# A change to a kernel

A Trainium2 kernel in raw Bass. Each change is traced through the code before it is run; then its result is given, and at the end why.

## The inputs

From the reference program:

~~~python
kernel_name = 'mk_audio_tower_d2_tok_audfeat256_r4_2e3963'
~~~

The reference program's inputs, by name, type and shape:

~~~text
x: float32 [128, 256, 64]
L0_tok_w: float32 [5, 1, 64]
L0_tok_b: float32 [64]
L0_tok_gamma: float32 [64]
L0_tok_beta: float32 [64]
L0_tok_alpha: float32 [64]
L0_attn_W: float32 [64, 64]
L0_ffn_Wq_pk: float32 [64, 512]
L0_ffn_pk_keys: float32 [2, 64, 8, 32]
L0_ffn_Wq: float32 [64, 512]
L0_ffn_keys_table: float32 [32768, 64]
L0_ffn_values_table: float32 [32768, 64]
L0_ffn_Wo: float32 [512, 64]
L1_attn_Wqkv: float32 [64, 192]
L1_attn_Wout: float32 [64, 64]
L1_attn_bout: float32 [64]
L1_attn_gamma: float32 [64]
L1_attn_beta: float32 [64]
L1_ffn_gamma: float32 [64]
L1_ffn_beta: float32 [64]
L1_ffn_Wr: float32 [64, 8]
L1_ffn_br: float32 [8]
L1_ffn_W1: float32 [8, 64, 128]
L1_ffn_b1: float32 [8, 128]
L1_ffn_W2: float32 [8, 128, 64]
L1_ffn_b2: float32 [8, 64]
~~~

## The kernel

This version passes the check below. Parts that the changes do not touch are left out, as marked.

~~~python
from collections import namedtuple
from contextlib import ExitStack
import numpy as np
import concourse.bass as bass
from concourse import mybir
F32 = mybir.dt.float32
F16 = mybir.dt.float16
BF16 = mybir.dt.bfloat16
U32 = mybir.dt.uint32
I32 = mybir.dt.int32
ALU = mybir.AluOpType
ACT = mybir.ActivationFunctionType
AX = mybir.AxisListType
B, T_IN, C = 128, 256, 64
TAPS, STRIDE = 5, 2
T = T_IN // STRIDE
PAIRS = B // 2
HEADS, SIDES, SUBKEYS, DKEY = 8, 2, 64, 32
GROUPS = SIDES * HEADS
TOPK = 16
KV = 2 * C
E, HID = 8, 128
L1_HEADS = 8
NEG = -3.0e38
FLOOR = -1000.0
CHOSEN = float(np.exp(16.5))
EPS_TOK, EPS = 1e-3, 1e-5
Q_SCALE = C ** -0.5
DENSE = 6
GATHERED = HEADS - DENSE
PICKS = GATHERED * TOPK
CHUNKS = SUBKEYS * SUBKEYS // 128
BEATS = DENSE * CHUNKS
HALF = SUBKEYS // 2
LAYOUTS = 4
MAP_OF = (1, 4, 3, 2)
PER_LAYOUT = CHUNKS // LAYOUTS
QUAD = 4
QUADS = BEATS // QUAD
TAB_RING = 4
EW_RING = 12
PS_RING = 3
MASK_AT = 1.5
LAG = 9
RING = 4
MOV_RING = 2 + DENSE % 2
HALF_TABLE = SUBKEYS * SUBKEYS // 2
SEGMENTS = []
# ... lines 49 to 53 left out
CAND = _off
CANDP = CAND + CAND % 4
ROWS = {}
# ... lines 57 to 62 left out
ROW_WORDS = _at
Pair = namedtuple("Pair", "n half par")
def spread(first, last, hops):
    hops = [(hop.split(":") + ["1"])[:2] for hop in hops.split()]
    shares = [float(share) for _, share in hops]
    return {name: first + (last - first) * sum(shares[:k]) / sum(shares[:-1]) for k, (name, _) in enumerate(hops)}
TAIL_END = LAG + 6
SELECT_AT = 6
UNITS_END = SELECT_AT + 0.4 * BEATS
SELECT_END = CHUNKS * (DENSE - 1) + 4
SELECT_US = 66.0
UNIT_US = 9.35
def at_select(us):
    if us < 4 * UNIT_US:
        return SELECT_AT + (UNITS_END - SELECT_AT) * us / (4 * UNIT_US)
    return UNITS_END + (SELECT_END - UNITS_END) * (us - 4 * UNIT_US) / (SELECT_US - 4 * UNIT_US)
def at_unit(u, us):
    return at_select(UNIT_US * u + us)
FRONT = spread(at_unit(3, 0) + 2, BEATS - 2,
               "xin_tr:3 x2t:3 conv:8 stats:6 mean:6 dev:20 var:16 root1:4 h0:8 root2:3 xh1:4 gram:2 gram_copy:2 "
               "attn_m:2 attn_m_copy:2 attn0:2 h1:4 root3:3 xh2:4 xh2_tr")
def at_prep(d, beat):
    return CHUNKS * ((d - 1) % DENSE) + LAG + beat
FILLS = ((0, 1), (1, 3), (3, 5))
FILL_AT = (0.25, 6.25, 8.25)
FIRST_FILL_AT = (5.25, 8.25, 10.25)
def at_fill(d, part):
    return at_prep(d, (FILL_AT if d > 0 else FIRST_FILL_AT)[part])
EARLY = {"queries": 1, "q_copy": 2.4}
BACK = spread(TAIL_END + 1, BEATS - 5,
# ... lines 93 to 96 left out
SUMS_AT = SELECT_END + 0.5
GATHER_AT = SUMS_AT + 7 - BEATS
GATHER_STEP = (BEATS - 28) / (2 * GATHERED * TOPK)
def mov_slot(d):
    return 2 if DENSE % 2 and d == DENSE - 1 else d % 2
def at_weigh(m, part):
    return at_gather(m + 1, 0) + 5 + 0.72 * TOPK * GATHER_STEP * part / 4
def at_gather(m, k):
    return GATHER_AT + GATHER_STEP * (TOPK * m + k)
def at_add(m):
    return SUMS_AT + 7.5 * m
def after_dense(d):
    ready = CHUNKS * (d + 1) + LAG
    return ready + 0.7, ready + 3.25
BANK_ORDER = [k for _, k in sorted([(after_dense(d)[1] % BEATS, ("dense", d)) for d in range(DENSE)]
                                   + [(at_fill(d, i), ("map", 3 * d + i))
                                      for d in range(DENSE) for i in range(3)])]
def bank_use(pair, kind, k):
    at = BANK_ORDER.index((kind, k))
    period = pair.n + (kind == "dense" and k == DENSE - 1) - (kind == "map" and k < 3)
    before = 2 + len(BANK_ORDER) * period + at
    if not isinstance(period, int):
        return before
    if period < 0:
        return k
    if period == 0:
        return before + (at <= BANK_ORDER.index(("dense", DENSE - 1)))
    if period == PAIRS - 1:
        return before - sum(BANK_ORDER.index(("map", i)) < at for i in range(3))
    return 2 + len(BANK_ORDER) * period - 3 if period == PAIRS else before
def interleave(*chains):
    due = [[next(chain, None), chain] for chain in chains]
    while True:
        left = [d for d in due if d[0] is not None]
        if not left:
            return
        nearest = min(left, key=lambda d: d[0])
        nearest[0] = next(nearest[1], None)
def over_pairs(eng, front, select, prep, tail, back, weigh, sums, dense):
    def period(own, before, ahead, later):
        chains = []
        if before is not None:
            chains.append(tail(before))
        if own is not None:
            chains.append(prep(own))
        if before is not None:
            chains.append(back(before))
        if ahead is not None:
            chains.append(select(ahead))
        if later is not None:
            chains.append(front(later))
        if own is not None:
            chains += [weigh(own), sums(own), dense(own)]
        interleave(*chains)
    def numbered(n):
        return Pair(n, n // 2, n % 2) if 0 <= n < PAIRS else None
    interleave(front(numbered(0)))
    interleave(select(numbered(0)), front(numbered(1)))
    period(numbered(0), None, numbered(1), numbered(2))
    with eng.Fori(0, (PAIRS - 4) // 4) as it:
        for q in range(4):
            period(*(Pair(4 * it + q + k, 2 * it + (q + k) // 2, (q + k) % 2) for k in (1, 0, 2, 3)))
    for n in range(PAIRS - 3, PAIRS + 1):
        period(numbered(n), numbered(n - 1), numbered(n + 1), numbered(n + 2))
def positive(value):
    return not isinstance(value, int) or value > 0
def build(nc, x, rows, conv_m, attn_w_src, wqpk_t, keys_t, wq, table, wo, wqkv, wout, wr, w1, b1_t, w2, dense_t, out):
    ctx = ExitStack()
    def sb(name, shape, dt=F32):
        return ctx.enter_context(nc.sbuf_tensor(name, shape, dt))
    def sem(name):
        return ctx.enter_context(nc.semaphore(name))
    def psum(name, shape):
        return ctx.enter_context(nc.psum_tensor(name, shape, F32))
# ... lines 171 to 184 left out
    eps_ln = sb("eps_ln", [T, 1])
    rank_sel = sb("rank_sel", [128, CHUNKS, 128], F16)
    piece_sel = sb("piece_sel", [128, PER_LAYOUT, 128], F16)
    conv_sb = sb("conv_sb", [128, 3, C])
    attn_w = sb("attn_w", [128, 128])
    score_w = sb("score_w", [128, GROUPS * SUBKEYS])
    wq_sb = sb("wq_sb", [128, HEADS * C])
# ... lines 192 to 198 left out
    def rc(name):
        a, b = ROWS[name]
        return row[:, a:b]
    def rc2(name):
        return rc(name)[:, None, :].to_broadcast([T, 2, C])
# ... lines 204 to 253 left out
    rank_hot = [sb(f"rank_hot{p}", [T, TOPK, SIDES, SUBKEYS], F16) for p in range(2)]
    mov = [sb(f"mov{d}", [128, 1 + LAYOUTS, 2 * T], F16) for d in range(MOV_RING)]
    tab = sb("tab", [128, TAB_RING, QUAD, KV])
    ew = sb("ew", [128, EW_RING, 4 * T])
    dense_t_sb = sb("dense_t_sb", [128, 2 * T])
    gath = sb("gath", [T, RING, TOPK, KV])
    wqpk_sb = gath[0:DKEY, 0, :, :]
# ... lines 261 to 307 left out
    y_e = attn_o[:, :, :, :].rearrange("t p a b -> t p (a b)").rearrange("t p (e c) -> t p e c", e=E)
    y_sum = z
    h_out = [sb(f"h_out{p}", [T, 2, C]) for p in range(2)]
    p_s = [psum(f"p_s{k}", [128, 512]) for k in range(PS_RING)]
    p_g = psum("p_g", [128, 512])
    p_d = psum("p_d", [128, 512])
    p_f = psum("p_f", [128, 512])
# ... lines 315 to 317 left out
    pool_ones = sem("pool_ones")
    pool_consts = sem("pool_consts")
# ... lines 320 to 352 left out
    bank_free = sem("bank_free")
    pieces_ready = sem("pieces_ready")
    ranks_ready = sem("ranks_ready")
    map_tr = sem("map_tr")
    tab_loaded = [sem(f"tab_loaded{k}") for k in range(TAB_RING)]
    pair_mm = sem("pair_mm")
    dense_e_ready = sem("dense_e_ready")
    dense_w_ready = sem("dense_w_ready")
    quad_done = sem("quad_done")
    dense_out_ready = sem("dense_out_ready")
    dense_tr = sem("dense_tr")
    q_mm = sem("q_mm")
# ... lines 365 to 404 left out
    out_done = [sem(f"out_done{p}") for p in range(2)]
    waits_passed = sem("waits_passed")
    N_CONST_DMAS = 14
    BUILT = 10
    POOL_CONSTS = 14
    def hold(eng, s, value):
        eng.wait_ge(s, value)
        eng.sem_inc(waits_passed, 1)
    x_pairs = x.rearrange("(n p) (t k) c -> n t p (k c)", p=2, k=2)
    out_pairs = out.rearrange("(n p) t c -> n t p c", p=2)
    def of_pair(pairs, n):
        return pairs[n] if isinstance(n, int) else pairs[bass.ds(n, 1)].rearrange("o t p j -> (o t) p j")
    block = ctx.enter_context(nc.Block())
    @block.sync
    def _(sp):
        for dst, src in ((row[:, :], rows), (attn_w[:, :], attn_w_src), (wqpk_sb, wqpk_t), (keys_sb, keys_t),
                         (conv_sb[:, :, :], conv_m), (wq_sb[:, :], wq), (wo_sb[:, :, :], wo),
                         (wqkv_sb[:, :, :], wqkv), (wout_sb[:, :, :], wout), (wr_sb[:, :], wr),
                         (w1_sb[:, :, :], w1)):
            sp.dma_start(dst, src).then_inc(consts_loaded, 16)
        def load(pair):
            if positive(pair.n - 1 if isinstance(pair.n, int) else pair.n):
                hold(sp, xin_tr, pair.n - 1)
            sp.dma_start(xin[pair.par][:, :, :], of_pair(x_pairs, pair.n)).then_inc(x_loaded[pair.par], 16)
        def tables(pair):
            for u in range(QUADS):
                d, q = divmod(u, CHUNKS // QUAD)
                free = QUADS * pair.n + u - TAB_RING + 1
                if positive(free):
                    hold(sp, quad_done, free)
                sp.dma_start(tab[:, u % TAB_RING, :, :], dense_t[d, :, QUAD * q:QUAD * q + QUAD, :]
                             ).then_inc(tab_loaded[u % TAB_RING], 16)
        def store(pair):
            hold(sp, out_ready, pair.n + 1)
            sp.dma_start(of_pair(out_pairs, pair.n), h_out[pair.par][:, :, :]).then_inc(out_done[pair.par], 16)
        load(Pair(0, 0, 0))
        load(Pair(1, 0, 1))
        load(Pair(2, 1, 0))
        tables(Pair(0, 0, 0))
        with sp.Fori(0, (PAIRS - 4) // 2) as it:
            for q in range(2):
                load(Pair(2 * it + q + 3, it + q + 1, 1 - q))
                tables(Pair(2 * it + q + 1, it + q, 1 - q))
                store(Pair(2 * it + q, it, q))
        load(Pair(PAIRS - 1, (PAIRS - 1) // 2, 1))
        for n in range(PAIRS - 3, PAIRS):
            tables(Pair(n, n // 2, n % 2))
            store(Pair(n - 1, (n - 1) // 2, (n - 1) % 2))
        store(Pair(PAIRS - 1, (PAIRS - 1) // 2, 1))
        for p in range(2):
            sp.wait_ge(out_done[p], 16 * (PAIRS // 2) + 16)
    @block.gpsimd
    def _(pool):
        G = nc.gpsimd
        G.memset(ident[:, :], 0.0).then_inc(pool_ones, 1)
        G.memset(causal[:, :], 0.0).then_inc(pool_ones, 1)
        G.memset(blocks[:, :], 1.0).then_inc(pool_ones, 1)
        G.memset(mean_w[:, :], 1.0 / 128).then_inc(pool_ones, 1)
        G.memset(x2t[:, :, :].rearrange("q p t -> q (p t)"), 0.0).then_inc(pool_ones, 1)
        G.memset(attn_m[:, :], 0.0).then_inc(pool_ones, 1)
        G.memset(cand_i[:, :, :].rearrange("t g c -> t (g c)"), 0.0).then_inc(pool_ones, 1)
        G.memset(eps_tok[:, :], EPS_TOK).then_inc(pool_ones, 1)
        G.memset(rank_sel[:, :, :].rearrange("k c m -> k (c m)"), 1.0).then_inc(pool_ones, 1)
        G.memset(piece_sel[:, :, :].rearrange("k c m -> k (c m)"), 1.0).then_inc(pool_ones, 1)
        pool.wait_ge(pool_ones, BUILT)
        G.affine_select(out=ident[:, :], in_=ident[:, :], pattern=[[-1, 128]], compare_op=ALU.not_equal,
                        fill=1.0, base=0, channel_multiplier=1).then_inc(pool_consts, 1)
        G.affine_select(out=causal[:, :], in_=causal[:, :], pattern=[[-1, T]], compare_op=ALU.is_ge,
                        fill=NEG, base=0, channel_multiplier=1).then_inc(pool_consts, 1)
        b8 = blocks[:, :].rearrange("r (g j) -> r g j", g=2 * L1_HEADS)
        G.affine_select(out=b8, in_=b8, pattern=[[-8, 2 * L1_HEADS], [0, 8]], compare_op=ALU.is_ge,
                        fill=0.0, base=0, channel_multiplier=1).then_inc(pool_consts, 1)
        pool.wait_ge(pool_consts, 3)
        G.affine_select(out=b8, in_=b8, pattern=[[8, 2 * L1_HEADS], [0, 8]], compare_op=ALU.is_ge,
                        fill=0.0, base=7, channel_multiplier=-1).then_inc(pool_consts, 1)
        G.iota(iota_k[:, :], pattern=[[1, SUBKEYS]], base=0, channel_multiplier=0,
               allow_small_or_imprecise_dtypes=True).then_inc(pool_consts, 1)
        G.iota(iota_c[:, :], pattern=[[1, CANDP]], base=0, channel_multiplier=0,
               allow_small_or_imprecise_dtypes=True).then_inc(pool_consts, 1)
        G.iota(iota_e[:, :], pattern=[[1, E]], base=0, channel_multiplier=0,
               allow_small_or_imprecise_dtypes=True).then_inc(pool_consts, 1)
        G.iota(table_base[:, :], pattern=[[2 * HALF_TABLE, GATHERED]], base=HALF_TABLE, channel_multiplier=0,
               allow_small_or_imprecise_dtypes=True).then_inc(pool_consts, 1)
        G.iota(rank_left[:, :], pattern=[[-1, TOPK]], base=TOPK, channel_multiplier=0,
               allow_small_or_imprecise_dtypes=True).then_inc(pool_consts, 1)
        G.memset(eps_ln[:, :], EPS).then_inc(pool_consts, 1)
        pool.wait_ge(pool_consts, 10)
        G.tensor_copy(ident_bf[:, :], ident[:, :]).then_inc(pool_consts, 1)
        G.tensor_copy(ident_h[:, :], ident[:, :]).then_inc(pool_consts, 1)
        b4 = blocks[:, :].rearrange("r (p g j) -> r p g j", p=2, g=L1_HEADS)
        G.tensor_tensor(head_of[:, :], b4[:, 0, :, 0], b4[:, 1, :, 0], ALU.add).then_inc(pool_ones, 1)
        pool.wait_ge(pool_consts, 12)
        pool.wait_ge(pool_ones, BUILT + 1)
        for h1 in range(2):
            for h0 in range(2):
                first = PER_LAYOUT * (2 * h1 + h0)
                side0 = rank_sel[0:SUBKEYS, first:first + PER_LAYOUT, :].rearrange("k c (l i) -> k (c l) i", i=HALF)
                G.affine_select(out=side0, in_=side0, pattern=[[0, HALF], [-1, HALF]], compare_op=ALU.is_equal,
                                fill=0.0, base=-HALF * h0, channel_multiplier=1).then_inc(pool_ones, 1)
        pool.wait_ge(pool_ones, BUILT + 5)
        for h1 in range(2):
            for h0 in range(2):
                first = PER_LAYOUT * (2 * h1 + h0)
                side1 = rank_sel[SUBKEYS:128, first:first + PER_LAYOUT, :].rearrange("k c (l i) -> k (c l) i", i=HALF)
                G.affine_select(out=side1, in_=side1, pattern=[[-1, HALF], [0, HALF]], compare_op=ALU.is_equal,
                                fill=0.0, base=-HALF * h1, channel_multiplier=1).then_inc(pool_ones, 1)
        pool.wait_ge(pool_ones, BUILT + 9)
        for part in range(4):
            rows_of = piece_sel[HALF * part:HALF * part + HALF, :, :].rearrange("k c (l i) -> k (c l) i", i=HALF)
            G.affine_select(out=rows_of, in_=rows_of, pattern=[[-(part // 2), HALF], [part // 2 - 1, HALF]],
                            compare_op=ALU.is_equal, fill=0.0, base=0, channel_multiplier=1).then_inc(pool_ones, 1)
            pool.wait_ge(pool_ones, BUILT + 10 + part)
        pool.wait_ge(consts_loaded, 16 * N_CONST_DMAS)
        G.affine_select(out=attn_w[:, :], in_=attn_w[:, :], pattern=[[1, 128]], compare_op=ALU.is_gt,
                        fill=0.0, base=0, channel_multiplier=-1).then_inc(pool_consts, 1)
        pool.sem_inc(pool_consts, 1)
        def gather(pair):
            for m in range(2 * GATHERED):
                p, h = divmod(m, GATHERED)
                if h == 0:
                    yield at_gather(m, 0) - 0.2
                    hold(pool, idx_ready, 2 * pair.n + p + 1)
                if positive(2 * GATHERED * pair.n + m - RING + 1):
                    yield at_gather(m, 0) - 0.1
                    hold(pool, summed, 2 * GATHERED * pair.n + m - RING + 1)
                slot = (2 * GATHERED * pair.par + m) % RING
                for k in range(TOPK):
                    yield at_gather(m, k)
                    at = TOPK * h + k
                    beat = BEATS * pair.n + int(at_gather(m, k))
                    if not isinstance(beat, int) or beat > 0:
                        hold(pool, pair_mm, beat)
                    G.indirect_dma_start(
                        out=gath[:, slot, k, :], out_offset=None, in_=table[:, :],
                        in_offset=bass.IndirectOffsetOnAxis(ap=idx[pair.par][:, p, at:at + 1], axis=0),
                    ).then_inc(gathered[pair.par][m], 16)
        def add_up(pair, m):
            p, h = divmod(m, GATHERED)
            slot = (2 * GATHERED * pair.par + m) % RING
            head = 2 * GATHERED * pair.n + m
            hold(pool, scaled, head + 1)
            for i, half in enumerate((8, 4, 2)):
                if i > 0:
                    hold(pool, halved, 3 * head + i)
                G.tensor_tensor(gath[:, slot, 0:half, :], gath[:, slot, 0:half, :], gath[:, slot, half:2 * half, :],
                                ALU.add).then_inc(halved, 1)
            hold(pool, halved, 3 * head + 3)
            G.tensor_tensor(kv[pair.par][:, p, :, h, :], gath[:, slot, 0, :].rearrange("t (s c) -> t s c", s=2),
                            gath[:, slot, 1, :].rearrange("t (s c) -> t s c", s=2), ALU.add).then_inc(summed, 1)
        def sums(pair):
            for m in range(2 * GATHERED):
                yield at_add(m) - BEATS
                beat = BEATS * pair.n + int(at_add(m))
                hold(pool, pair_mm, beat)
                add_up(pair, m)
        interleave(gather(Pair(0, 0, 0)))
        with pool.Fori(0, PAIRS // 2 - 1) as it:
# ... lines 562 to 564 left out
        last = Pair(PAIRS - 1, (PAIRS - 1) // 2, 1)
# ... lines 566 to 568 left out
    def _(dve):
        V = nc.vector
        V_sync = dve.drain
        def newton(var, eps, r0, tmp, dst):
            V.scalar_tensor_tensor(tmp[:, 0, :], var, eps, r0[:, :], ALU.add, ALU.mult)
            V_sync()
            V.scalar_tensor_tensor(tmp[:, 1, :], tmp[:, 0, :], -0.5, r0[:, :], ALU.mult, ALU.mult)
            V_sync()
            V.scalar_tensor_tensor(dst[:, :], tmp[:, 1, :], 1.5, r0[:, :], ALU.add, ALU.mult)
            V_sync()
        def stats(src, stats6, mv, ready):
            for p in range(2):
                V.bn_stats(stats6[:, p, :], src[:, p, :])
            V_sync()
            for p in range(2):
                last = V.bn_aggr(mv[:, p, :], stats6[:, p, :])
            last.then_inc(ready, 1)
            V_sync()
        def normalise(dst, src, mv, rstd):
            for p in range(2):
                last = V.tensor_scalar(dst[:, p, :], src[:, p, :], mv[:, p, 0:1], rstd[:, p:p + 1],
                                       ALU.subtract, ALU.mult)
            return last
# ... lines 592 to 798 left out
        def prepare(pair, d):
            hots = [rank_hot[p][:, :, :, :].rearrange("t r s (c i) -> t r s c i", i=2) for p in range(2)]
            for p in range(2):
                yield at_fill(d, 0) + 2 * p - 10.2
                if p == 0 and positive(3 * DENSE * pair.n + 3 * d - 2):
                    dve.wait_ge(map_tr, 3 * DENSE * pair.n + 3 * d - 2)
                shape = [T, TOPK * SIDES, SUBKEYS // 2, 2]
                V.tensor_tensor(hots[p].rearrange("t r s c i -> t (r s) c i"),
                                iota_k[:, :].rearrange("t (c i) -> t c i", i=2)[:, None, :, :].to_broadcast(shape),
                                rank_key[:, DENSE * p + d, :, :, :].rearrange("t r s i -> t (r s) i")[:, :, None, :]
                                .to_broadcast(shape), ALU.is_equal)
            V_sync()
            for p in range(2):
                yield at_fill(d, 0) + p - 6.2
                V.tensor_tensor(hots[p][:, :, 0, :, :], hots[p][:, :, 0, :, :],
                                rank_val[:, DENSE * p + d, :, None, :].to_broadcast([T, TOPK, SUBKEYS // 2, 2]),
                                ALU.mult).then_inc(ranks_ready, 1)
        def prep(pair):
            for d in range(1, DENSE):
                yield from prepare(pair, d)
        def mask(pair, c):
            dve.wait_ge(dense_e_ready, BEATS * pair.n + c + 1)
            four = ew[:, (c - 3) % EW_RING:(c - 3) % EW_RING + 4, :]
            V.scalar_tensor_tensor(four[:, :, 2 * T:4 * T], four[:, :, 0:2 * T], CHOSEN, four[:, :, 2 * T:4 * T],
                                   ALU.is_gt, ALU.mult).then_inc(dense_w_ready, 1)
        def dense(pair):
            for c in range(3, BEATS, 4):
                if c + MASK_AT < BEATS:
                    yield c + MASK_AT
                    mask(pair, c)
        def tail(pair):
            for c in range(3, BEATS, 4):
                if c + MASK_AT >= BEATS:
                    yield c + MASK_AT - BEATS
                    mask(pair, c)
        def nothing(pair):
            return iter(())
        def back(pair):
            done = pair.n
            count = pair.n + 1
            def attention(p):
# ... lines 840 to 849 left out
                V.tensor_tensor(attn_o[:, p, :, :].rearrange("t a b -> t (a b)").rearrange("t (h d) -> t h d", h=HEADS),
                                px[:, p, :].rearrange("t (h d) -> t h d", h=HEADS),
                                row_inv[:, :, None].to_broadcast([T, HEADS, C]), ALU.mult).then_inc(attn_o_ready, 1)
            yield from attention(0)
            yield from attention(1)
# ... lines 855 to 961 left out
        dve.wait_ge(consts_loaded, 16 * N_CONST_DMAS)
        dve.wait_ge(pool_consts, POOL_CONSTS)
        dve.sem_inc(y_taken, 1)
        V.reciprocal(rank_inv[:, :], rank_left[:, :])
        V_sync()
        over_pairs(dve, front, select, prep, tail, back, nothing, nothing, dense)
    @block.scalar
    def _(act):
        A = nc.scalar
# ... lines 971 to 975 left out
        A.preload_act_table_set("natural_log_exp_and_others")
        act.wait_ge(pool_consts, POOL_CONSTS)
        for r in range(TOPK):
            A.activation(ident_rank[:, r, :], ident[:, :], ACT.Copy, scale=float(TOPK - r))
# ... lines 980 to 982 left out
        last.then_inc(score_ready, 1)
        def root(var, log, rstd0, ready, bias, scale=1.0):
            A.activation(log[:, :], var, ACT.Ln, bias=bias[:, 0:1], scale=scale)
            act.drain()
            A.activation(rstd0[:, :], log[:, :], ACT.Exp, scale=-0.5).then_inc(ready, 1)
# ... lines 988 to 1008 left out
        def select(pair):
            count = pair.n + 1
            yield EARLY["q_copy"] + 0.8
            act.wait_ge(xh2_tr, count)
            A.copy(xh2_t[pair.par][:, :], p_f[:, 0:128]).then_inc(xh2_t_ready, 1)
            for u in range(4):
                yield at_unit(u, 0) - (0.8 if u == 0 else 2.4)
                act.wait_ge(sim_mm, 4 * pair.n + u + 1)
                A.copy(sim[:, u, :, :].rearrange("t h k -> t (h k)"), p_f[:, :]).then_inc(sim_ready, 1)
            yield at_select(48.5)
            act.wait_ge(fin_d_ready, count)
            A.activation(fin_e[:, :, :], fin_d[:, :, :], ACT.Exp).then_inc(fin_e_ready, 1)
            yield max(at_select(49.0), BACK["root1"] + 1)
            A.copy(h1[pair.par][:, :, :], h1_new[:, :, :]).then_inc(h1_kept, 1)
            yield from prepare(pair, 0)
        def prepare(pair, d):
            for part, (first, last) in enumerate(FILLS):
                yield at_fill(d, part) + (2.15 if part == 0 else 1.15)
                act.wait_ge(map_tr, 3 * DENSE * pair.n + 3 * d + part + 1)
                A.copy(mov[mov_slot(d)][:, first:last, :].rearrange("q a t -> q (a t)"),
                       p_g[:, 0:2 * T * (last - first)]).then_inc(bank_free, 1)
        def prep(pair):
            for d in range(1, DENSE):
                yield from prepare(pair, d)
        def exponent(pair, c):
            act.wait_ge(pair_mm, BEATS * pair.n + c + 1)
            A.activation(ew[:, c % EW_RING, :], p_s[c % PS_RING][:, :], ACT.Exp).then_inc(dense_e_ready, 1)
        def empty(pair, d):
            act.wait_ge(quad_done, QUADS * pair.n + CHUNKS // QUAD * (d + 1))
            A.copy(dense_t_sb[:, :], p_d[:, 0:2 * T]).then_inc(dense_out_ready, 1)
        def keep_dense(pair, d):
            act.wait_ge(dense_tr, DENSE * pair.n + d + 1)
            for p in range(2):
                g = HEADS * p + GATHERED + d
                last = A.activation(kv[pair.par][:, p, :, GATHERED + d, :],
                                    p_g[:, 128 * p:128 * p + 128].rearrange("t (s c) -> t s c", s=2), ACT.Copy,
                                    scale=fin_r[pair.par][:, g:g + 1])
            last.then_inc(bank_free, 1)
        def dense(pair):
            for c in range(BEATS - 1):
                if c > LAG and (c - LAG) % CHUNKS == 0:
                    yield after_dense((c - LAG) // CHUNKS - 1)[0]
                    empty(pair, (c - LAG) // CHUNKS - 1)
                yield c + 1
                exponent(pair, c)
        def tail(pair):
            yield 0
            exponent(pair, BEATS - 1)
            yield after_dense(DENSE - 1)[0] - BEATS
            empty(pair, DENSE - 1)
            yield after_dense(DENSE - 1)[1] + 1.15 - BEATS
            keep_dense(pair, DENSE - 1)
# ... lines 1061 to 1074 left out
        def sums(pair):
            for kind, k in BANK_ORDER:
                if kind == "dense" and k < DENSE - 1:
                    yield after_dense(k)[1] + 1.15
                    keep_dense(pair, k)
# ... lines 1080 to 1154 left out
    def _(pe):
        M = nc.tensor.matmul
        TR = nc.tensor.transpose
# ... lines 1158 to 1164 left out
        def lanes(p):
            return slice(C * p, C * p + C)
# ... lines 1167 to 1216 left out
        def prepare(pair, d):
            def fill(part):
                use = bank_use(pair, "map", 3 * d + part)
                if positive(use):
                    hold(pe, bank_free, use)
            for p in range(2):
                yield at_fill(d, 0) + p
                if p == 0:
                    fill(0)
                hold(pe, ranks_ready, 2 * DENSE * pair.n + 2 * d + p + 1)
                for r in range(TOPK):
                    last = M(p_g[:, T * p:T * p + T], rank_hot[p][:, r, :, :].rearrange("t s i -> t (s i)"),
                             ident_rank[:, r, :], start=(r == 0), stop=(r == TOPK - 1))
            last.then_inc(map_tr, 1)
            yield at_fill(d, 1)
            if d == 0:
                hold(pe, pieces_ready, pair.n + 1)
            fill(1)
            for half in range(2):
                for p in range(2):
                    at = 2 * T * half + T * p
                    last = M(p_g[:, at:at + T], pieces[pair.par][:, p, d, half, :, :, :].rearrange("t s w i -> t (s w i)"),
                             ident_h[:, :], start=True, stop=True)
            last.then_inc(map_tr, 1)
            yield at_fill(d, 2)
            fill(2)
            for half in range(2):
                for p in range(2):
                    at = 2 * T * half + T * p
                    for s in range(SIDES):
                        last = M(p_g[64 * s:64 * s + 64, at:at + T],
                                 pieces[pair.par][:, p, d, (half + s) % 2, s, :, :].rearrange("t w i -> t (w i)"),
                                 ident_h[:, :], start=True, stop=True)
            last.then_inc(map_tr, 1)
        def prep(pair):
            for d in range(1, DENSE):
                yield from prepare(pair, d)
        def pair_sums(pair, c):
            d = c // CHUNKS
            if c % CHUNKS == 0:
                hold(pe, bank_free, bank_use(pair, "map", 3 * d + 2) + 1)
            last_user = c - PS_RING if c >= PS_RING else max(k for k in range(BEATS) if k % PS_RING == c) - BEATS
            if positive(BEATS * pair.n + last_user + 1):
                hold(pe, dense_e_ready, BEATS * pair.n + last_user + 1)
            bank = p_s[c % PS_RING]
            layout, k = divmod(c % CHUNKS, PER_LAYOUT)
            M(bank[:, 0:2 * T], rank_sel[:, c % CHUNKS, :], mov[mov_slot(d)][:, 0, :], start=True, stop=True)
            M(bank[:, 2 * T:4 * T], piece_sel[:, k, :], mov[mov_slot(d)][:, MAP_OF[layout], :], start=True, stop=True
              ).then_inc(pair_mm, 1)
        def product(pair, c):
            d, k = divmod(c, CHUNKS)
            u, i = divmod(c, QUAD)
            hold(pe, dense_w_ready, BEATS // 4 * pair.n + c // 4 + 1)
            if i == 0:
                hold(pe, tab_loaded[u % TAB_RING], 16 * (QUADS // TAB_RING) * pair.n + 16 * (u // TAB_RING) + 16)
            if k == 0 and positive(DENSE * pair.n + d):
                hold(pe, dense_out_ready, DENSE * pair.n + d)
            last = M(p_d[:, 0:2 * T], tab[:, u % TAB_RING, i, :], ew[:, c % EW_RING, 2 * T:4 * T],
                     start=(k == 0), stop=(k == CHUNKS - 1))
            if i == QUAD - 1:
                last.then_inc(quad_done, 1)
        def cross(pair, d):
            hold(pe, dense_out_ready, DENSE * pair.n + d + 1)
            hold(pe, bank_free, bank_use(pair, "dense", d))
            for p in range(2):
                last = TR(p_g[:, 128 * p:128 * p + 128], dense_t_sb[:, T * p:T * p + T], ident[:, :])
            last.then_inc(dense_tr, 1)
        def dense(pair):
            for c in range(BEATS):
                yield c
                pair_sums(pair, c)
                yield c + 0.5
                if c >= LAG:
                    product(pair, c - LAG)
        def tail(pair):
            for c in range(BEATS - LAG, BEATS):
                yield c + LAG - BEATS + 0.5
                product(pair, c)
            yield after_dense(DENSE - 1)[1] - BEATS
            cross(pair, DENSE - 1)
        def sums(pair):
            for kind, k in BANK_ORDER:
                if kind == "dense" and k < DENSE - 1:
                    yield after_dense(k)[1]
                    cross(pair, k)
        def back(pair):
            done = pair.n
            count = pair.n + 1
# ... lines 1305 to 1414 left out
        def nothing(pair):
            return iter(())
        over_pairs(pe, front, select, prep, tail, back, nothing, sums, dense)
    ctx.close()
def kernel(**inputs):
# ... lines 1420 to 1428 left out
    def twice(a):
        return np.concatenate([a, a], axis=0)
    def diagonal(a):
        z = np.zeros((2 * a.shape[0], 2 * a.shape[1]), np.float32)
        z[:a.shape[0], :a.shape[1]] = a
        z[a.shape[0]:, a.shape[1]:] = a
        return z
# ... lines 1436 to 1443 left out
    arrays = {
# ... lines 1445 to 1454 left out
        "wout": np.tile(g["L1_attn_Wout"].reshape(-1, C // L1_HEADS, C).transpose(1, 0, 2), (2 * L1_HEADS, 1, 1)),
# ... lines 1456 to 1464 left out
    args = [nc.dram_tensor(f"in_{k}", v.shape, F32, kind="ExternalInput").ap() for k, v in arrays.items()]
    out = nc.dram_tensor("out", (B, T, C), F32, kind="ExternalOutput").ap()
# ... lines 1467 to 1470 left out
~~~

## The check

Each version is built for the chip and then run in the instruction-level simulator with its race detector on. The run must end, and the outputs must be finite and agree with the reference within bounds. A version can fail by a data race, a semaphore race, a deadlock, NaN or inf, wrong values, a read of memory that it has not written, or a refusal by the build. The simulator fills memory that was never written with NaN and refuses most reads of bytes that still belong to an earlier tile.

## Change 1, to the kernel above

~~~diff
--- before.py
+++ after.py
@@ -23,7 +23,8 @@
 L1_HEADS = 8
 NEG = -3.0e38
 FLOOR = -1000.0
-CHOSEN = float(np.exp(16.5))
+STEEP = 256.0
+RANK_OFFSET = -16.5
 EPS_TOK, EPS = 1e-3, 1e-5
 Q_SCALE = C ** -0.5
 DENSE = 6
@@ -38,10 +39,11 @@
 QUAD = 4
 QUADS = BEATS // QUAD
 TAB_RING = 4
-EW_RING = 12
-PS_RING = 3
-MASK_AT = 1.5
+EW_RING = 16
 LAG = 9
+RANKS_X_AT, EXPONENTS_AT, RANKS_AT, EXPONENTS_X_AT = 0.4, 1.4, 2.2, 2.8
+PENALTY_AT, EXP_AT, EXP_X_AT, MASK_AT = 1.0, 2.0, 3.4, 3.2
+PRODUCT_AT = 0.9
 RING = 4
 MOV_RING = 2 + DENSE % 2
 HALF_TABLE = SUBKEYS * SUBKEYS // 2
@@ -185,6 +187,7 @@
     eps_ln = sb("eps_ln", [T, 1])
     rank_sel = sb("rank_sel", [128, CHUNKS, 128], F16)
     piece_sel = sb("piece_sel", [128, PER_LAYOUT, 128], F16)
+    rank_off = sb("rank_off", [128, 1])
     conv_sb = sb("conv_sb", [128, 3, C])
     attn_w = sb("attn_w", [128, 128])
     score_w = sb("score_w", [128, GROUPS * SUBKEYS])
@@ -254,7 +257,7 @@
     rank_hot = [sb(f"rank_hot{p}", [T, TOPK, SIDES, SUBKEYS], F16) for p in range(2)]
     mov = [sb(f"mov{d}", [128, 1 + LAYOUTS, 2 * T], F16) for d in range(MOV_RING)]
     tab = sb("tab", [128, TAB_RING, QUAD, KV])
-    ew = sb("ew", [128, EW_RING, 4 * T])
+    ew = sb("ew", [128, EW_RING, 2 * T])
     dense_t_sb = sb("dense_t_sb", [128, 2 * T])
     gath = sb("gath", [T, RING, TOPK, KV])
     wqpk_sb = gath[0:DKEY, 0, :, :]
@@ -308,7 +311,8 @@
     y_e = attn_o[:, :, :, :].rearrange("t p a b -> t p (a b)").rearrange("t p (e c) -> t p e c", e=E)
     y_sum = z
     h_out = [sb(f"h_out{p}", [T, 2, C]) for p in range(2)]
-    p_s = [psum(f"p_s{k}", [128, 512]) for k in range(PS_RING)]
+    p_s = [psum(f"p_s{k}", [128, 512]) for k in range(2)]
+    p_r = psum("p_r", [128, 512])
     p_g = psum("p_g", [128, 512])
     p_d = psum("p_d", [128, 512])
     p_f = psum("p_f", [128, 512])
@@ -355,10 +359,15 @@
     ranks_ready = sem("ranks_ready")
     map_tr = sem("map_tr")
     tab_loaded = [sem(f"tab_loaded{k}") for k in range(TAB_RING)]
-    pair_mm = sem("pair_mm")
-    dense_e_ready = sem("dense_e_ready")
-    dense_w_ready = sem("dense_w_ready")
-    quad_done = sem("quad_done")
+    ranks_x_mm = sem("ranks_x_mm")
+    penalty_ready = sem("penalty_ready")
+    exponents_x_mm = sem("exponents_x_mm")
+    weights_x_ready = sem("weights_x_ready")
+    exponents_mm = sem("exponents_mm")
+    exp_ready = sem("exp_ready")
+    ranks_mm = sem("ranks_mm")
+    weights_ready = sem("weights_ready")
+    product_done = sem("product_done")
     dense_out_ready = sem("dense_out_ready")
     dense_tr = sem("dense_tr")
     q_mm = sem("q_mm")
@@ -405,7 +414,7 @@
     out_done = [sem(f"out_done{p}") for p in range(2)]
     waits_passed = sem("waits_passed")
     N_CONST_DMAS = 14
-    BUILT = 10
+    BUILT = 13
     POOL_CONSTS = 14
     def hold(eng, s, value):
         eng.wait_ge(s, value)
@@ -431,7 +440,7 @@
                 d, q = divmod(u, CHUNKS // QUAD)
                 free = QUADS * pair.n + u - TAB_RING + 1
                 if positive(free):
-                    hold(sp, quad_done, free)
+                    hold(sp, product_done, QUAD * free)
                 sp.dma_start(tab[:, u % TAB_RING, :, :], dense_t[d, :, QUAD * q:QUAD * q + QUAD, :]
                              ).then_inc(tab_loaded[u % TAB_RING], 16)
         def store(pair):
@@ -465,7 +474,11 @@
         G.memset(cand_i[:, :, :].rearrange("t g c -> t (g c)"), 0.0).then_inc(pool_ones, 1)
         G.memset(eps_tok[:, :], EPS_TOK).then_inc(pool_ones, 1)
         G.memset(rank_sel[:, :, :].rearrange("k c m -> k (c m)"), 1.0).then_inc(pool_ones, 1)
-        G.memset(piece_sel[:, :, :].rearrange("k c m -> k (c m)"), 1.0).then_inc(pool_ones, 1)
+        signed = piece_sel[:, :, :].rearrange("k (b s i) m -> k b s (i m)", s=2, i=2)
+        G.memset(signed[:, :, 0, :], 1.0).then_inc(pool_ones, 1)
+        G.memset(signed[:, :, 1, :], -1.0).then_inc(pool_ones, 1)
+        G.memset(rank_off[0:SUBKEYS, :], 0.0).then_inc(pool_ones, 1)
+        G.memset(rank_off[SUBKEYS:128, :], RANK_OFFSET).then_inc(pool_ones, 1)
         pool.wait_ge(pool_ones, BUILT)
         G.affine_select(out=ident[:, :], in_=ident[:, :], pattern=[[-1, 128]], compare_op=ALU.not_equal,
                         fill=1.0, base=0, channel_multiplier=1).then_inc(pool_consts, 1)
@@ -531,9 +544,9 @@
                 for k in range(TOPK):
                     yield at_gather(m, k)
                     at = TOPK * h + k
-                    beat = BEATS * pair.n + int(at_gather(m, k))
+                    beat = BEATS * pair.n + int(at_gather(m, k)) - LAG
                     if not isinstance(beat, int) or beat > 0:
-                        hold(pool, pair_mm, beat)
+                        hold(pool, product_done, beat)
                     G.indirect_dma_start(
                         out=gath[:, slot, k, :], out_offset=None, in_=table[:, :],
                         in_offset=bass.IndirectOffsetOnAxis(ap=idx[pair.par][:, p, at:at + 1], axis=0),
@@ -554,8 +567,8 @@
         def sums(pair):
             for m in range(2 * GATHERED):
                 yield at_add(m) - BEATS
-                beat = BEATS * pair.n + int(at_add(m))
-                hold(pool, pair_mm, beat)
+                beat = BEATS * pair.n + int(at_add(m)) - LAG
+                hold(pool, product_done, beat)
                 add_up(pair, m)
         interleave(gather(Pair(0, 0, 0)))
         with pool.Fori(0, PAIRS // 2 - 1) as it:
@@ -816,21 +829,16 @@
         def prep(pair):
             for d in range(1, DENSE):
                 yield from prepare(pair, d)
-        def mask(pair, c):
-            dve.wait_ge(dense_e_ready, BEATS * pair.n + c + 1)
-            four = ew[:, (c - 3) % EW_RING:(c - 3) % EW_RING + 4, :]
-            V.scalar_tensor_tensor(four[:, :, 2 * T:4 * T], four[:, :, 0:2 * T], CHOSEN, four[:, :, 2 * T:4 * T],
-                                   ALU.is_gt, ALU.mult).then_inc(dense_w_ready, 1)
+        def mask(pair, g):
+            dve.wait_ge(exp_ready, QUADS * pair.n + g + 1)
+            dve.wait_ge(ranks_mm, QUADS * pair.n + g + 1)
+            slot = QUAD * g % EW_RING
+            two = ew[:, slot:slot + 2, :].rearrange("m c t -> m (c t)")
+            V.scalar_tensor_tensor(two, p_r[:, :], 0.0, two, ALU.is_gt, ALU.mult).then_inc(weights_ready, 1)
         def dense(pair):
-            for c in range(3, BEATS, 4):
-                if c + MASK_AT < BEATS:
-                    yield c + MASK_AT
-                    mask(pair, c)
-        def tail(pair):
-            for c in range(3, BEATS, 4):
-                if c + MASK_AT >= BEATS:
-                    yield c + MASK_AT - BEATS
-                    mask(pair, c)
+            for g in range(QUADS):
+                yield QUAD * g + MASK_AT
+                mask(pair, g)
         def nothing(pair):
             return iter(())
         def back(pair):
@@ -964,7 +972,7 @@
         dve.sem_inc(y_taken, 1)
         V.reciprocal(rank_inv[:, :], rank_left[:, :])
         V_sync()
-        over_pairs(dve, front, select, prep, tail, back, nothing, nothing, dense)
+        over_pairs(dve, front, select, prep, nothing, back, nothing, nothing, dense)
     @block.scalar
     def _(act):
         A = nc.scalar
@@ -1025,16 +1033,30 @@
             for part, (first, last) in enumerate(FILLS):
                 yield at_fill(d, part) + (2.15 if part == 0 else 1.15)
                 act.wait_ge(map_tr, 3 * DENSE * pair.n + 3 * d + part + 1)
-                A.copy(mov[mov_slot(d)][:, first:last, :].rearrange("q a t -> q (a t)"),
-                       p_g[:, 0:2 * T * (last - first)]).then_inc(bank_free, 1)
+                into = mov[mov_slot(d)][:, first:last, :].rearrange("q a t -> q (a t)")
+                if part == 0:
+                    A.activation(into, p_g[:, 0:2 * T], ACT.Identity, bias=rank_off[:, 0:1]).then_inc(bank_free, 1)
+                else:
+                    A.copy(into, p_g[:, 0:2 * T * (last - first)]).then_inc(bank_free, 1)
         def prep(pair):
             for d in range(1, DENSE):
                 yield from prepare(pair, d)
-        def exponent(pair, c):
-            act.wait_ge(pair_mm, BEATS * pair.n + c + 1)
-            A.activation(ew[:, c % EW_RING, :], p_s[c % PS_RING][:, :], ACT.Exp).then_inc(dense_e_ready, 1)
+        def penalty(pair, g):
+            bank = p_s[g % 2]
+            act.wait_ge(ranks_x_mm, QUADS * pair.n + g + 1)
+            A.activation(bank[:, :], bank[:, :], ACT.Relu, scale=-STEEP).then_inc(penalty_ready, 1)
+        def exponent(pair, g):
+            slot = QUAD * g % EW_RING
+            act.wait_ge(exponents_mm, QUADS * pair.n + g + 1)
+            A.activation(ew[:, slot:slot + 2, :].rearrange("m c t -> m (c t)"), p_s[(g + 1) % 2][:, :], ACT.Exp
+                         ).then_inc(exp_ready, 1)
+        def exponent_x(pair, g):
+            slot = QUAD * g % EW_RING + 2
+            act.wait_ge(exponents_x_mm, QUADS * pair.n + g + 1)
+            A.activation(ew[:, slot:slot + 2, :].rearrange("m c t -> m (c t)"), p_s[g % 2][:, :], ACT.Exp, scale=-1.0
+                         ).then_inc(weights_x_ready, 1)
         def empty(pair, d):
-            act.wait_ge(quad_done, QUADS * pair.n + CHUNKS // QUAD * (d + 1))
+            act.wait_ge(product_done, BEATS * pair.n + CHUNKS * (d + 1))
             A.copy(dense_t_sb[:, :], p_d[:, 0:2 * T]).then_inc(dense_out_ready, 1)
         def keep_dense(pair, d):
             act.wait_ge(dense_tr, DENSE * pair.n + d + 1)
@@ -1045,15 +1067,18 @@
                                     scale=fin_r[pair.par][:, g:g + 1])
             last.then_inc(bank_free, 1)
         def dense(pair):
-            for c in range(BEATS - 1):
-                if c > LAG and (c - LAG) % CHUNKS == 0:
-                    yield after_dense((c - LAG) // CHUNKS - 1)[0]
-                    empty(pair, (c - LAG) // CHUNKS - 1)
-                yield c + 1
-                exponent(pair, c)
+            for g in range(QUADS):
+                yield QUAD * g + PENALTY_AT
+                penalty(pair, g)
+                if g > LAG // QUAD and (g - LAG // QUAD) % (CHUNKS // QUAD) == 0:
+                    d = (g - LAG // QUAD) // (CHUNKS // QUAD) - 1
+                    yield after_dense(d)[0]
+                    empty(pair, d)
+                yield QUAD * g + EXP_AT
+                exponent(pair, g)
+                yield QUAD * g + EXP_X_AT
+                exponent_x(pair, g)
         def tail(pair):
-            yield 0
-            exponent(pair, BEATS - 1)
             yield after_dense(DENSE - 1)[0] - BEATS
             empty(pair, DENSE - 1)
             yield after_dense(DENSE - 1)[1] + 1.15 - BEATS
@@ -1251,30 +1276,53 @@
         def prep(pair):
             for d in range(1, DENSE):
                 yield from prepare(pair, d)
-        def pair_sums(pair, c):
-            d = c // CHUNKS
-            if c % CHUNKS == 0:
-                hold(pe, bank_free, bank_use(pair, "map", 3 * d + 2) + 1)
-            last_user = c - PS_RING if c >= PS_RING else max(k for k in range(BEATS) if k % PS_RING == c) - BEATS
-            if positive(BEATS * pair.n + last_user + 1):
-                hold(pe, dense_e_ready, BEATS * pair.n + last_user + 1)
-            bank = p_s[c % PS_RING]
-            layout, k = divmod(c % CHUNKS, PER_LAYOUT)
-            M(bank[:, 0:2 * T], rank_sel[:, c % CHUNKS, :], mov[mov_slot(d)][:, 0, :], start=True, stop=True)
-            M(bank[:, 2 * T:4 * T], piece_sel[:, k, :], mov[mov_slot(d)][:, MAP_OF[layout], :], start=True, stop=True
-              ).then_inc(pair_mm, 1)
+        def ranks_x(pair, g):
+            if g % (CHUNKS // QUAD) == 0:
+                hold(pe, bank_free, bank_use(pair, "map", 3 * (g // (CHUNKS // QUAD)) + 2) + 1)
+            if positive(QUADS * pair.n + g):
+                hold(pe, exp_ready, QUADS * pair.n + g)
+            d, k = divmod(QUAD * g, CHUNKS)
+            for i in range(2):
+                last = M(p_s[g % 2][:, 2 * T * i:2 * T * i + 2 * T], rank_sel[:, k + 2 + i, :], mov[mov_slot(d)][:, 0, :],
+                         start=(i == 0), stop=False, skip_group_check=True)
+            last.then_inc(ranks_x_mm, 1)
+        def exponents_x(pair, g):
+            d, k = divmod(QUAD * g, CHUNKS)
+            layout, k = divmod(k, PER_LAYOUT)
+            hold(pe, penalty_ready, QUADS * pair.n + g + 1)
+            for i in range(2):
+                last = M(p_s[g % 2][:, 2 * T * i:2 * T * i + 2 * T], piece_sel[:, k + 2 + i, :],
+                         mov[mov_slot(d)][:, MAP_OF[layout], :], start=False, stop=True, skip_group_check=True)
+            last.then_inc(exponents_x_mm, 1)
+        def exponents(pair, g):
+            if positive(QUADS * pair.n + g):
+                hold(pe, weights_x_ready, QUADS * pair.n + g)
+            d, k = divmod(QUAD * g, CHUNKS)
+            layout, k = divmod(k, PER_LAYOUT)
+            for i in range(2):
+                last = M(p_s[(g + 1) % 2][:, 2 * T * i:2 * T * i + 2 * T], piece_sel[:, k + i, :],
+                         mov[mov_slot(d)][:, MAP_OF[layout], :], start=True, stop=True)
+            last.then_inc(exponents_mm, 1)
+        def ranks(pair, g):
+            if positive(QUADS * pair.n + g):
+                hold(pe, weights_ready, QUADS * pair.n + g)
+            d, k = divmod(QUAD * g, CHUNKS)
+            for i in range(2):
+                last = M(p_r[:, 2 * T * i:2 * T * i + 2 * T], rank_sel[:, k + i, :], mov[mov_slot(d)][:, 0, :],
+                         start=True, stop=True)
+            last.then_inc(ranks_mm, 1)
         def product(pair, c):
             d, k = divmod(c, CHUNKS)
             u, i = divmod(c, QUAD)
-            hold(pe, dense_w_ready, BEATS // 4 * pair.n + c // 4 + 1)
             if i == 0:
+                hold(pe, weights_ready, QUADS * pair.n + u + 1)
                 hold(pe, tab_loaded[u % TAB_RING], 16 * (QUADS // TAB_RING) * pair.n + 16 * (u // TAB_RING) + 16)
+            if i == 2:
+                hold(pe, weights_x_ready, QUADS * pair.n + u + 1)
             if k == 0 and positive(DENSE * pair.n + d):
                 hold(pe, dense_out_ready, DENSE * pair.n + d)
-            last = M(p_d[:, 0:2 * T], tab[:, u % TAB_RING, i, :], ew[:, c % EW_RING, 2 * T:4 * T],
-                     start=(k == 0), stop=(k == CHUNKS - 1))
-            if i == QUAD - 1:
-                last.then_inc(quad_done, 1)
+            M(p_d[:, 0:2 * T], tab[:, u % TAB_RING, i, :], ew[:, c % EW_RING, :], start=(k == 0),
+              stop=(k == CHUNKS - 1)).then_inc(product_done, 1)
         def cross(pair, d):
             hold(pe, dense_out_ready, DENSE * pair.n + d + 1)
             hold(pe, bank_free, bank_use(pair, "dense", d))
@@ -1282,15 +1330,31 @@
                 last = TR(p_g[:, 128 * p:128 * p + 128], dense_t_sb[:, T * p:T * p + T], ident[:, :])
             last.then_inc(dense_tr, 1)
         def dense(pair):
-            for c in range(BEATS):
-                yield c
-                pair_sums(pair, c)
-                yield c + 0.5
+            for g in range(QUADS):
+                c = QUAD * g
+                yield c + RANKS_X_AT
+                ranks_x(pair, g)
+                yield c + PRODUCT_AT
                 if c >= LAG:
                     product(pair, c - LAG)
+                yield c + EXPONENTS_AT
+                exponents(pair, g)
+                yield c + 1 + PRODUCT_AT
+                if c + 1 >= LAG:
+                    product(pair, c + 1 - LAG)
+                yield c + RANKS_AT
+                ranks(pair, g)
+                yield c + EXPONENTS_X_AT
+                exponents_x(pair, g)
+                yield c + 2 + PRODUCT_AT
+                if c + 2 >= LAG:
+                    product(pair, c + 2 - LAG)
+                yield c + 3 + PRODUCT_AT
+                if c + 3 >= LAG:
+                    product(pair, c + 3 - LAG)
         def tail(pair):
             for c in range(BEATS - LAG, BEATS):
-                yield c + LAG - BEATS + 0.5
+                yield c + LAG - BEATS + PRODUCT_AT
                 product(pair, c)
             yield after_dense(DENSE - 1)[1] - BEATS
             cross(pair, DENSE - 1)
~~~

### Trace

1. Hunks in order.
- Constants: `CHOSEN` goes; `STEEP` 256, `RANK_OFFSET` -16.5, `EW_RING` 16, new schedule offsets.
- New SBUF `rank_off` [128,1]; `ew` becomes [128,16,256], 16 KiB against 24 KiB.
- PSUM: two `p_s` banks plus `p_r`, three banks as before.
- Four semaphores replaced by nine; `BUILT` 13.
- SP `tables` waits on `product_done` at `QUAD * free`.
- Pool: signed `piece_sel` memsets, `rank_off` memsets; `gather` and `sums` pace on `product_done`, minus `LAG`.
- DVE `mask` per quad, reading `p_r`; its tail becomes `nothing`.
- ACT: biased copy into `mov`; `penalty`, `exponent`, `exponent_x`; `empty` waits on `product_done`.
- PE: `ranks_x`, `exponents_x`, `exponents`, `ranks`, reworked `product`, `dense`, `tail`.

2. Counts. CHUNKS 32, BEATS 192, QUADS 48, PER_LAYOUT 8. Memsets before the wait: nine old, two for `piece_sel`, two for `rank_off`, 13 = `BUILT`. The later `BUILT + 1/5/9/10` waits are relative and shift with it. `piece_sel` chunk c = 4b+2s+i, so chunks 2,3,6,7 hold -1, the ones `exponents_x` takes as `k + 2 + i` with k in {0,4}. `affine_select` keeps the sign where it does not fill.

3. `rank_off` is written by Pool under `pool_ones`; Pool waits on 13 before any `pool_consts` increment, and ACT waits `pool_consts` at 14 before its first `prepare`. The read is ordered. It is an fp32 per-partition SBUF bias, and the Trainium skill's page "ScalarE: Activation LUTs" puts identity in every set, so no table change arises. `penalty` writes fp32 into PSUM, a 4-byte write.

4. Arithmetic. Old: exp(rank sum) > exp(16.5). New: side 1 partitions 64..127 carry -16.5, `rank_sel` picks one row per side, so the sum is R-16.5. If the ranks are the integers 0..16 that `ident_rank` scales suggest, half-integers are exact in F16. `mask` tests `p_r > 0`, the same condition. For chunks 2,3: relu(-256(R-16.5)) is 0 when chosen, at least 128 otherwise; adding -S and taking exp(-x) gives exp(S) or exp(S-128), negligible.

5. Does `exponents_x` add onto the penalty or overwrite it? The Trainium skill's page "PSUM — Partial Sum Buffer" states that a first matmul clears the bits of the whole bank, that ACT writes leave bits alone, and that a matmul without the flag adds where the bit is set. `ranks_x` uses `start=(i == 0)`: i=0 clears the bank and sets columns 0..255, i=1 finds 256..511 clear, overwrites and sets them. Between `ranks_x(g)` at 4g+0.4 and `exponents_x(g)` at 4g+2.8, `exponents(g)` starts in `p_s[(g+1)%2]`, `ranks` in `p_r`, `product` in `p_d`. No start touches `p_s[g%2]`, so both halves accumulate onto the penalty.

6. Bank `p_s[0]` by hand. g=0: `ranks_x` writes, `penalty` after `ranks_x_mm` 1, `exponents_x` after `penalty_ready` 1, `exponent_x` after `exponents_x_mm` 1. g=1: `exponents` writes `p_s[0]` after `hold(pe, weights_x_ready, 1)`, `exponent` reads after `exponents_mm` 2. g=2: `ranks_x` holds `exp_ready` 2, which is `exponent(1)`. At the pair boundary, `exponent(47)` reads `p_s[0]`; next pair `ranks_x(0)` holds `exp_ready` 48. `exponent_x(47)` reads `p_s[1]`; `exponents(0)` holds `weights_x_ready` 48. Every handover has its wait. `p_r`: `ranks(g)` holds `weights_ready` g, `mask(g)` waits `ranks_mm` g+1.

7. `ew` reads. `product(c)` at i=0 holds `weights_ready` u+1 (slots 0,1 masked after `exp_ready`), at i=2 `weights_x_ready` u+1. 192 mod 16 = 0, so slots line up over pairs.

8. Can `exponent(g)` overwrite slots still read? Quad g reuses slots of quad g-4, read by products 4g-16..4g-13, issued at c+9.9, the last at 4g-3.1. `exponents(g)` issues at 4g+1.4. The same PSUM page states matmuls start and complete in program order, so `exponents_mm` g+1 implies those products finished. The stronger chain exists too: ACT `exponent(g)` also follows `mask(g-4)` since `ranks(g-1)` held `weights_ready` g-1 before `exponents(g)`. At the boundary, quad 0 reuses quad 44's slots (products 176..179, done in-period); quad 1 needs 180..183, with 183 in `tail` at 0.9; quad 3 at 13.4 needs up to 191, in `tail` at 8.9. All precede.

9. Deadlock within the quad. PE order at g: `ranks_x` needs `exponent(g-1)`; `exponents` needs `exponent_x(g-1)`, which needs `exponents_x(g-1)`, earlier on PE; `ranks` needs `mask(g-1)`; `exponents_x` needs `penalty(g)`, which needs `ranks_x(g)`. Each of these PE waits points to an ACT or DVE item whose own PE source has a smaller time. ACT times (1.0, 2.0, 3.4) and DVE (3.2) all exceed their PE sources (0.4, 1.4, 2.8, 2.2). The last items, 191.2 and 191.4, fit the period, so dropping the DVE tail loses no mask.

10. `empty`. g > 2 and (g-2) % 8 == 0: g=10,18,..,42 give d=0..4; `tail` gives d=5. For d=0: time 41.7, between `penalty` 41.0 and `exponent` 42.0. It waits `product_done` 32; product 31 issues at 40.9. Product 32 at 41.9 holds `dense_out_ready` 1. On ACT, `penalty(10)` before it needs only `ranks_x(10)` at 40.4. No cycle. Tail: `empty(5)` at 9.7 waits 192; product 191 at 8.9, product 0 at 9.9 holds `dense_out_ready` 6n.

11. `mov` reuse. Slot d%2 is refilled for d at 32(d-1)+9.25 onward, after PE matmuls of `prepare` signal `map_tr`; the last readers, of d-2, issue before 32(d-1). For d=0 of the next pair, fills start at 160+14.25, after d=4 ends at 160. The read side holds `bank_free` in `ranks_x` at g%8 == 0, the first reader of each d.

12. Tables. free = 48n+u-3; `product_done` 4·free means quad u-4 finished, the slot's last user. First wait u=4 at value 4; last value 4·(48·63+44), below the total 12288.

13. Pool pacing. UNITS_END 82.8, SELECT_END 164, SUMS_AT 164.5, GATHER_AT -20.5, step 164/64. The last gather is at 140.9, waiting 131; `at_add` gives 164,172,179,187, waits 155..178. `product_done` at time t is about t-9, matching the old `pair_mm` pacing within one beat. Negative offsets for n ≥ 1 point into the previous period: n=1, m=0 waits 192-20-9 = 163. All are reachable, last pair included. The interleaving with `weigh`, `back` and `select` lies in lines left out.

14. Semaphore counts. Each new semaphore has one incrementing engine, and ACT and DVE queues are FIFO, so each value names one instruction. Per pair: 48 each, 192 for `product_done`, as the waits assume.

15. Same-engine neighbours. `penalty` reads and writes its own bank in one instruction; the next ACT access to that bank, `exponent_x`, waits through PE. `mask` works in place on slots no other DVE instruction touches until four quads later, behind a semaphore chain.

16. Weighing. No certain fault was found. The riskiest new access is `exponents_x` accumulating onto ACT-written PSUM, closed by `start=(i == 0)` in `ranks_x` and `hold(pe, penalty_ready, ...)`. Residual risks are the `ew` reuse resting on matmul order and cross-chain waits in omitted parts. The forecast is a pass.

Verdict before the run: it passes the check (chance of passing: 77 in 100).

### Result

The version failed with a data race.

~~~text
RaceCondition: Serialization hazard (Pool instruction with Q7 core 4 writing SBUF partitions 64-79 then Pool instruction with Q7 core 0 writing SBUF partitions 64-79): the earlier instruction is Pool instruction #15 and engine Pool is only synchronized with Pool instructions through #4 when the current instruction issues; two Q7 cores both reading, or both writing, the same 16 SBUF partitions at the same time can corrupt data and hang the Pool engine (seen on trn2 hardware). Make the Pool engine wait for the earlier instruction's completion before it issues the current one.
Earlier instruction:
I-1382 :  PL Memset out=[dt.float16@piece_sel_set+256:[[1024, 128], [512, 2], [1, 256]]] mode=Const constant=48128  update:S[pool_ones]++1
Current instruction:
I-1384 :  PL Memset out=[dt.float32@rank_off_set+64:[[1, 64], [1, 1]]] mode=Const constant=3246653440  update:S[pool_ones]++1
~~~

## Trying a fix

The message pairs two Pool memsets. I-1382, Pool instruction #15, writes -1.0 to `piece_sel` over 128 partitions, so core 4 serves 64-79. I-1384 writes `rank_off[SUBKEYS:128, :]`. Its cores are counted from start partition 64, so core 0 serves 64-79. Core 0 may finish its share of I-1382 and go on while core 4 still writes. Pool is synchronized only through #4, because its `pool_ones` wait comes after the memsets. Change 1's partition-64 memset set this off; the others there start at 0. A repair by a wait at this memset must complete the twelve earlier memsets first: nine, two for `piece_sel`, one for `rank_off`, which is `BUILT - 1`. Waiting immediately before the shifted memset covers them all. The printed `side1` and `rows_of` selects already have waits for earlier work on their partitions.

~~~diff
--- before.py
+++ after.py
@@ -479,4 +479,5 @@
         G.memset(signed[:, :, 1, :], -1.0).then_inc(pool_ones, 1)
         G.memset(rank_off[0:SUBKEYS, :], 0.0).then_inc(pool_ones, 1)
+        pool.wait_ge(pool_ones, BUILT - 1)
         G.memset(rank_off[SUBKEYS:128, :], RANK_OFFSET).then_inc(pool_ones, 1)
         pool.wait_ge(pool_ones, BUILT)
~~~

The wait at 12 counts exactly the memsets before it, so none can still be writing when core 0 starts on partition 64. The thirteenth increment follows the wait, and the existing wait at `BUILT` covers it before the selects. No count or space changes, and the wait cannot block. What remains is a fault hidden behind this early stop, chiefly in the penalty accumulation in PSUM or in left-out chains; the printed waits there hold, so a pass is likely. Chance of passing: 82 in 100.

The patched version passed the check.

The run confirms that the wait removes the conflict and that the rest passes the check; no chip run of it is shown. The patch cures the fault: the thirteenth memset waits for the twelve before it. It gives up only the overlap of that memset with those, and keeps all of the change. Two phrases above are too strong. A repair need not wait for the first `rank_off` memset, which writes only partitions 0-63; the count of 12 includes it harmlessly. The wait does hold Pool until the twelve are done; what it cannot do is deadlock, because all twelve increments come from memsets issued before it. No other printed Pool write shows the same slip.

## Why change 1 failed

The deciding rule is that a Pool instruction's cores are counted from its operand's start partition, and two cores must not both write, or both read, the same 16 partitions at once, even in different tensors. The Trainium skill's page "GPSIMD Engine Reference" warns that consecutive Pool instructions are no barrier between cores. Before the change, the unwaited memsets all started at partition 0. The message reports corruption and hangs seen on trn2; no chip run of this kernel is shown.

The trace in hindsight. Steps 2 and 3 visited the lines and missed the neighbours. Step 2 only counted: "two for `rank_off`, 13 = `BUILT`", which is correct. Step 3 said "The read is ordered", checking Pool writer against ACT reader alone. Neither asked whether unwaited Pool memsets into different tensors can conflict. Step 15, "Same-engine neighbours", covered ACT and DVE and never Pool.

The printed code showed the warning: `rank_off[SUBKEYS:128, :]` is the only memset in that unwaited run starting above partition 0, while the offset writes to `rank_sel[SUBKEYS:128, ...]` and `piece_sel[HALF * part:...]` each stand behind a `pool_ones` wait.

Step 16 misplaced the risk: it named the `exponents_x` accumulation as the riskiest new access, and its residual risks left out the new Pool memsets. The dense-loop hunks are unchanged in the patched version, which passed.

To carry over. When a change adds a Pool instruction whose operand starts at a different partition from those of the Pool instructions near it, work out which core serves each group of 16 partitions. Where two different cores both write, or both read, one group, even in different tensors, check that Pool waits for the earlier instruction's completion before it issues the later one. Instructions that give the group to the same core do not have this conflict. Existing waits around similar offset writes in the passing code are a reason to ask this, though not each of them need be there for this rule.
